# A change to a kernel

A Trainium2 kernel in raw Bass. Each change is traced through the code before it is run; then its result is given, and at the end why.

## The inputs

From the reference program:

~~~python
kernel_name = 'mk_decoder_postln_d1_seqx_r4_ed4d60'
~~~

The reference program's inputs, by name, type and shape:

~~~text
x: float32 [4, 512, 256]
ctx_1024: float32 [4, 512, 256]
L0_attn_Wq: float32 [256, 256]
L0_attn_Wk: float32 [256, 256]
L0_attn_Wv: float32 [256, 256]
L0_attn_Wo: float32 [256, 256]
L0_attn_gamma: float32 [16]
L0_ffn_weight: float32 [256, 256]
L0_ffn_bias: float32 [256]
~~~

## The kernel

This version passes the check below. Parts that the changes do not touch are left out, as marked.

~~~python
import concourse.bass as bass
from concourse import mybir
from contextlib import ExitStack
F32, F32R, BF16, I16 = mybir.dt.float32, mybir.dt.float32r, mybir.dt.bfloat16, mybir.dt.int16
ALU = mybir.AluOpType
ACT = mybir.ActivationFunctionType
AX = mybir.AxisListType
B, S, E, H = 4, 512, 256, 16
D = E // H
P = 128
T = S // P
C = E // P
HC = H // C
# ... lines 14 to 17 left out
TOP_AT = (slice(0, 2), slice(0, 3, 2))
REST_AT = (slice(2, 3), slice(1, 2))
NORM = BLOCKS * D
ROWS = NORM + 4
# ... lines 22 to 32 stand in the diff
def column(n):
    return 2 * (n % 2) + n % GROUP // 2
def stacked(n):
    g = n // GROUP
    return QUAD * (g // 2) + 2 * (n % GROUP // 2) + g % 2
def head(n):
    g = n // GROUP
    return HC * (g // 2) + 2 * column(n) + g % 2
def decoder_layer(nc, x, ctx_in, Wq, Wk, Wv, Wo, gamma, weight, bias, out):
    es = ExitStack()
    with es:
# ... lines 44 to 47 left out
        def sem(name):
            return es.enter_context(nc.semaphore(name))
# ... lines 50 to 65 left out
        clamp_lo = sb("clamp_lo", [P, H])
        clamp_hi = sb("clamp_hi", [P, H])
# ... lines 68 to 79 left out
        q_stack = sb("q_stack", [P, H // 2, S], F32R)
        k_stack = sb("k_stack", [P, H // 2, S], F32R)
        v_sb = sb("v_sb", [P, T, H, 2 * D])
        e_sb = sb("e_sb", [P, SLOTS, PACK])
        gram = sb("gram", [P, PACK])
        oT = sb("oT", [P, C, S])
        y = sb("y", [P, T, E])
        x1 = sb("x1", [P, T, E])
# ... lines 88 to 102 left out
        s_ps = [ps(f"s_ps{i}", [P, 2 * S]) for i in range(WAYS)]
        z_ps = ps("z_ps", [P, S])
        o_ps = ps("o_ps", [P, S])
        m_ps = [ps(f"m_ps{i}", [P, S]) for i in range(2)]
# ... lines 107 to 116 left out
        stack_ld = [sem(f"stack_ld{c}") for c in range(C)]
        norm_ld = [sem(f"norm_ld{c}") for c in range(C)]
# ... lines 119 to 143 left out
        exp_free = sem("exp_free")
        wo_mm = sem("wo_mm")
        xat_mm = sem("xat_mm")
# ... lines 147 to 153 left out
        exp_done = sem("exp_done")
        oT_act = sem("oT_act")
        cT_act = sem("cT_act")
        gram_act = sem("gram_act")
        v_act = sem("v_act")
# ... lines 159 to 164 left out
        clamped = sem("clamped")
        cT_dve = sem("cT_dve")
        added = sem("added")
        seen = sem("seen")
        normed = sem("normed")
        step = sem("step")
        amax_dve = sem("amax_dve")
        scale_dve = sem("scale_dve")
        wT_dve = sem("wT_dve")
        quant = sem("quant")
# ... lines 175 to 180 stand in the diff
        rstd_ready = sem("rstd_ready")
        biased = sem("biased")
        x2_quant = sem("x2_quant")
        x2_pool = sem("x2_pool")
# ... lines 185 to 207 left out
        TOP, NORMS = 0, 2
# ... lines 209 to 299 left out
        def _(pe):
            mm, tr = nc.tensor.matmul, nc.tensor.transpose
            def x_transposed(pb, c, close):
                pe.wait_ge(x_in_ld[pb], 16)
                if close:
                    pe.wait_ge(added, past(4 * (pb - 2) + c + 1))
                elif pb == 1:
                    pe.wait_ge(*((norm_rest, 1) if c == 0 else (x_parts, C + 1)))
                bank = o_ps if pb == 1 else m_ps[c]
                for t in range(T):
                    last = tr(bank[:, t * P:(t + 1) * P], x2b[:, T * pb + t, c * P:(c + 1) * P], ident[:])
                last.then_inc(xT_mm, 1)
# ... lines 312 to 341 left out
            def norms(pb):
                pe.wait_ge(squared, 4 * pb + 4)
                pe.wait_ge(rest_dve, 4 * pb + 4)
                for c in range(C):
                    for side in range(2):
                        at = 64 * c + 32 * side
                        last = mm(m_ps[1][at:at + 32, :], norm_w[:, c, :], square[:, 2 * c + side, :], start=True, stop=True)
                last.then_inc(norm_mm, 1)
# ... lines 350 to 400 left out
            def context_gram(n, i):
                if i == 0:
                    pe.wait_ge(cT_act, n + 1)
                    pe.wait_ge(cT_dve, n + 1)
                if i == 2:
                    pe.wait_ge(gram_act, 3 * n + 1)
                for j in ((0,), (1, 3), (2,))[i]:
                    w, at = S - P * j, CTX_AT[j] - i * S
                    for k in range(C):
                        last = mm(m_ps[i % 2][:, at:at + w], cT[:, k, j * P:(j + 1) * P],
                                  cT[:, k, j * P:S], start=(k == 0), stop=(k == C - 1))
                last.then_inc(gram_mm, 1)
            def product(dst, p, h, j):
                w, n = P * (j + 1), stacked(2 * p + h)
                rows = slice(HALF * h, HALF * h + ROWS)
                return mm(dst, k_stack[rows, n, j * P:(j + 1) * P], q_stack[rows, n, 0:w], start=True, stop=True)
            def distances(b, p, first=False):
# ... lines 418 to 434 left out
                product(z_ps[:, 2 * P:4 * P], p, 1, 1).then_inc(z_half, 1)
                if again:
                    pe.wait_ge(exp_done, SCORES * b + 3 * p)
                for h in range(2):
                    product(s_ps[1][:, h * S:h * S + 3 * P], p, h, 2)
                for h in range(2):
                    product(s_ps[1][:, h * S + 3 * P:(h + 1) * S], p, h, 0).then_inc(b_mm, 1)
                pe.wait_ge(z_half, HC * b + p + 1)
                product(z_ps[:, 0:2 * P], p, 0, 1).then_inc(z_mm, 1)
            def attend(b, g, js=(3, 2, 1, 0)):
                if js[0] == 3:
                    pe.wait_ge(masked, H * b + GROUP * (g + 1))
                    if g == 0:
                        pe.wait_ge(v_act, 2 * b + 2)
                        pe.wait_ge(oT_act, past(2 * b))
                    if g == 2:
                        pe.wait_ge(oT_act, past(2 * b + 1))
                for j in js:
                    w = P * (j + 1)
                    for n in range(GROUP * g, GROUP * g + GROUP):
                        slot, q = n % SLOTS, column(n)
                        last = mm(o_ps[32 * q:32 * q + 32, 0:w], v_sb[:, j, head(n), :], e_sb[:, slot, KEY_AT[j]:KEY_AT[j] + w],
                                  start=(g % 2 == 0 and j == 3), stop=(g % 2 == 1 and j == 0))
                if js[-1] == 0:
                    last.then_inc(exp_free, 1)
            def project_out(b, p, scores):
                if scores:
# ... lines 462 to 489 stand in the diff
                if p == 1:
                    pe.wait_ge(added, past(4 * b + 3))
                elif prep:
                    pe.wait_ge(squared, 4 * b + 9)
                    pe.wait_ge(rest_dve, 4 * b + 9)
                for t in rows or (2 * p, 2 * p + 1):
                    pe.wait_ge(normed, 8 * b + t + 1)
                    for j in range(t + 1):
                        at = CTX_AT[j] + P * (t - j)
                        last = mm(m_ps[0][:, (t % 2) * E:(t % 2 + 1) * E], gram[:, at:at + P], x1[:, j, :],
                                  start=(j == 0), stop=(j == t))
                if t % 2:
                    last.then_inc(xat_mm, 1)
            def x2_transposed(b):
                pe.wait_ge(normed, 8 * b + 8)
                for c in range(C):
                    for t in range(T):
                        last = tr(x2T_at[b][c][:, t * P:(t + 1) * P], x2[:, T * b + t, c * P:(c + 1) * P], ident[:])
                last.then_inc(x2T_mm, 1)
# ... lines 509 to 567 stand in the diff
            pe.wait_ge(const_pool, 1)
            warmed(26)
            x_transposed(0, 0, False)
            x_transposed(0, 1, False)
# ... lines 572 to 612 left out
            pe.wait_ge(oT_act, past(1))
            for c in range(C):
                for k in range(C):
                    last = tr(o_ps[:, c * E + k * P:c * E + (k + 1) * P], wn[:, k, c * P:(c + 1) * P], ident[:])
            last.then_inc(wT_mm, 1)
            context_gram(0, 0)
            context_gram(0, 1)
            context_gram(0, 2)
            pe.wait_ge(wT_dve, 1)
# ... lines 622 to 630 stand in the diff
            x2_transposed(2)
            idled(6, z_ps)
            pe.wait_ge(amax_column, 1)
# ... lines 634 to 636 left out
            mm(banks[4][:, 0:1], ones_row, top, start=True, stop=True).then_inc(amax_spread, 1)
# ... lines 638 to 640 left out
            def quantised(b):
                pe.wait_ge(*((x2_pool, 1) if b == 2 else (x2_quant, (1, 2, 0, 3)[b])))
                for n in (2 * b, 2 * b + 1):
                    for t in range(2):
                        at = (2 * n + t) % T * P
# ... lines 646 to 666 left out
        def _(act):
            act_fn = nc.scalar.activation
            def x_transposed(pb, c, following=False):
                act.wait_ge(xT_mm, 2 * pb + c + 1)
                if following:
                    act_fn(next_high[:, c, :], o_ps[:], ACT.Copy).then_inc(xT_act, 1)
                else:
                    act.wait_ge(v_mm, 2 * pb)
                    act_fn(xT_high[:, c, :], m_ps[c][:], ACT.Copy).then_inc(xT_act, 1)
# ... lines 676 to 697 left out
            def pieces(pb, u, bank, first=None):
                piece_1(pb, u, bank, first)
                square_of(pb, u, bank, early=first is not None)
            def norm_1(pb):
                act.wait_ge(norm_mm, pb + 1)
                act.wait_ge(norm_st, 64 * pb - 32)
                act_fn(n_piece[:, 0, :], m_ps[1][:], ACT.Copy).then_inc(norm1, 1)
            def norms_out(pb):
                act.wait_ge(norm_rest, pb + 1)
                act.wait_ge(norm_ld[1], 64 * pb)
                for c in range(C):
                    for w in range(2):
                        at = 64 * c + 32 * w
                        act.dma_start(norm_dram[w, c * HC:(c + 1) * HC], n_piece[at:at + HC].bitcast(F32)).then_inc(norm_st, 16)
            def norm_1_first(c):
                act.wait_ge((norm_first, norm_mm)[c], 1)
                rows = slice(HALF * c, HALF * c + HALF)
                dst = n_piece[rows, 0, :] if c else norm_pair[rows, :]
                act_fn(dst, o_ps[rows, :], ACT.Copy).then_inc((norm1_first, norm1)[c], 1)
            def place(p):
                act.wait_ge(k_placed, p + 1)
                act_fn(k_stack[:, stacked(2 * p), :], m_ps[0][:], ACT.Identity, bias=ones_at[:, 0:1]).then_inc(placed_act, 1)
            def exps(b, p, parts=(0, 1, 2)):
                slot = 2 * p % SLOTS
                for i in parts:
                    if i == 0:
                        if p % 2 == 0:
                            act.wait_ge(exp_free, 4 * b + p // 2 + 1)
                        act.wait_ge(a_mm, H * b + 2 * p + 2)
                        act_fn(e_sb[:, slot:slot + 2, 0:S], s_ps[0][:].rearrange("p (h s) -> p h s", h=2),
                               ACT.Exp).then_inc(exp_done, 1)
                    elif i == 1:
                        act.wait_ge(z_mm, HC * b + p + 1)
                        act_fn(e_sb[:, slot:slot + 2, 2 * S:PACK], z_ps[:].rearrange("p (h s) -> p h s", h=2),
                               ACT.Exp).then_inc(exp_done, 1)
                    else:
# ... lines 734 to 739 stand in the diff
                act_fn(oT[:, c, :], o_ps[:], ACT.Copy).then_inc(oT_act, 1)
            def ctx_transposed(pb):
                act.wait_ge(cT_mm, 2 * pb + 1)
                act.wait_ge(gram_mm, 3 * pb)
                act_fn(cT[:, 0, :], m_ps[0][:], ACT.Copy).then_inc(cT_act, 1)
            def context_gram(pb, n):
                if n == 0:
                    act.wait_ge(xat_mm, past(2 * pb))
                act.wait_ge(gram_mm, 3 * pb + n + 1)
                a, z = n * S, min(n * S + S, PACK)
                act_fn(gram[:, a:z], m_ps[n % 2][:, 0:z - a], ACT.Copy).then_inc(gram_act, 1)
            def values(pb, n, first=False):
                act.wait_ge(exp_free, 4 * pb + 2)
                act.wait_ge(v_mm, 2 * pb + n + 1)
                bank = o_ps if first else m_ps[n]
                for t in range(2):
                    dst = v_sb[:, 2 * n + t].rearrange("p (a r) (z d) -> p a r z d", r=2, z=2)
                    s = bank[:, t * E:(t + 1) * E].rearrange("p (a r d) -> p a r d", r=2, d=D)
# ... lines 758 to 805 stand in the diff
            w_top("wq", wq_in)
            w_top("wv", wv_in)
            pieces(0, 0, first_bank[0], 0)
# ... lines 809 to 843 left out
            exps(0, 6, (1, 2))
            ctx_transposed(0)
            heads_out(0, 0)
            exps(0, 7)
            context_gram(0, 0)
# ... lines 849 to 858 stand in the diff
                for c in range(C):
                    last = act_fn(x2_near[:, b, c], x2T_at[b][c], ACT.Copy, scale=fin[:, 2:3])
                last.then_inc(scaled, 1)
            def closing(n):
                act.wait_ge(shift_ready, n + 1)
                for t in range(2):
                    at = 2 * n + t
                    act_fn(x2b[:, at, :], closed[n][:, t * E:(t + 1) * E], ACT.Identity, bias=shift[:, at:at + 1],
                           scale=row_rstd[:, at:at + 1]).then_inc(normed, 1)
# ... lines 868 to 875 left out
        def _(dve):
# ... lines 877 to 881 left out
            def x_split(pb, c, following=False):
                dve.wait_ge(xT_act, 2 * pb + c + 1)
                bank, high, low = (o_ps, next_high, next_low) if following else (m_ps[c], xT_high, xT_low)
                nc.vector.tensor_tensor(low[:, c, :], bank[:], high[:, c, :].bitcast(F32), ALU.subtract).then_inc(x_parts, 1)
# ... lines 886 to 892 left out
            def rests(pb, u, bank):
                dve.wait_ge(piece1, 4 * pb + u + 1)
                scale = q_scale[:, u // 2:u // 2 + 1] if u % 2 == 1 else 1.0
                dve.wait_ge(squared, 4 * pb + u + 1)
                nc.vector.scalar_tensor_tensor(piece[:, u, 1, :], bank[:, 0:S], scale, piece[:, u, 0, :].bitcast(F32),
                                               ALU.mult, ALU.subtract).then_inc(rest_dve, 1)
            def norm_rests(pb):
                dve.wait_ge(norm1, pb + 1)
                nc.vector.tensor_tensor(n_piece[:, 1, :], m_ps[1][:], n_piece[:, 0, :].bitcast(F32), ALU.subtract).then_inc(norm_rest, 1)
            def norm_rests_first(c):
                dve.wait_ge((norm1_first, norm1)[c], 1)
                rows = slice(HALF * c, HALF * c + HALF)
# ... lines 905 to 907 left out
                else:
                    nc.vector.tensor_tensor(norm_pair[HALF:P, :], o_ps[rows, :], norm_pair[rows, :].bitcast(F32),
                                            ALU.subtract).then_inc(norm_pair_set, 1)
            def clamp(b, h):
                dve.wait_ge(exp_done, SCORES * b + 3 * (h // 2) + 3)
# ... lines 913 to 918 stand in the diff
                nc.vector.tensor_copy(cT[:, 1, :], m_ps[1][:]).then_inc(cT_dve, 1)
            def ln_add(b, n, p):
                dve.wait_ge((wo_mm, xat_mm)[n], past(2 * b + p + 1))
                res = x1[:, 2 * p:2 * p + 2, :] if n else x2b[:, bass.ds(T * b + 2 * p, 2), :]
# ... lines 923 to 949 stand in the diff
                    nc.vector.tensor_scalar(dst, y[:, t, :], mean, rstd[:, t:t + 1],
# ... lines 951 to 1012 stand in the diff
            def rounded(src, scale, tmp, t):
                for c in range(C):
                    last = nc.vector.scalar_tensor_tensor(t[:, c], src[c], scale, tmp[:, c], ALU.mult, ALU.add)
                return last
            nc.vector.memset(q_stack[:, QUAD:H // 2, :].bitcast(F32), 1.0).then_inc(ones_set, 1)
# ... lines 1018 to 1032 left out
            def place(p):
# ... lines 1034 to 1036 left out
                nc.vector.tensor_scalar(q_stack[:, stacked(2 * p), :], m_ps[1][:], ones_at[:, 1:2], None, ALU.add).then_inc(placed_dve, 1)
# ... lines 1038 to 1102 left out
            clamp(0, 12)
            clamp(0, 13)
            clamp(0, 14)
            clamp(0, 15)
# ... lines 1107 to 1115 stand in the diff
            dve.wait_ge(amax_row, 1)
            nc.vector.tensor_reduce(top, banks[5][0:1, 0:P], AX.X, ALU.max).then_inc(amax_top, 1)
            dve.wait_ge(amax_spread, 1)
            link(nc.vector.tensor_scalar(fin[:, 0:1], banks[4][:, 0:1], 1e-12, None, ALU.max))
# ... lines 1120 to 1134 left out
            def row_statistics(n):
                dve.wait_ge(ffn_mm, n + 1)
                nc.vector.bn_stats(row_stat[:, n, :], closed[n].rearrange("p (t e) -> p e t", e=E)).then_inc(row_stats, 1)
            def row_variance(n):
                rows = slice(2 * n, 2 * n + 2)
# ... lines 1140 to 1143 left out
            def shifted(n):
                rows = slice(2 * n, 2 * n + 2)
# ... lines 1146 to 1171 left out
        def _(pool):
            g = nc.gpsimd
            def mask(b, h):
                pool.wait_ge(clamped, H * b + h + 1)
                e = e_sb[:, h % SLOTS, :]
                blocks = e[:, 384:1280].rearrange("p (a f) -> p a f", f=P)[:, 0:7:3, :]
                g.affine_select(out=blocks, in_=blocks, compare_op=ALU.is_gt, fill=0.0, base=0,
                                pattern=[[0, 3], [-1, P]], channel_multiplier=1)
# ... lines 1180 to 1185 stand in the diff
                    blk = gram[:, CTX_AT[j]:CTX_AT[j] + P]
                    last = g.affine_select(out=blk, in_=blk, compare_op=ALU.is_ge, fill=0.0, base=0,
                                           pattern=[[1, P]], channel_multiplier=-1)
                last.then_inc(gram_masked, 1)
            def rstds(k, p):
                pool.wait_ge(var_ready, k + 1)
                g.tensor_tensor(rstd[:, 2 * p:2 * p + 2], var_eps[:, 2 * p:2 * p + 2], neg_half[:, 0:2], ALU.pow).then_inc(rstd_ready, 1)
            def biased_x2(b):
# ... lines 1194 to 1217 stand in the diff
                            pattern=[[-1, P]], channel_multiplier=1).then_inc(const_pool, 1)
            pool.wait_ge(const_pool, 1)
            g.memset(placing[:].bitcast(F32), 0.0).then_inc(placing_clear, 1)
# ... lines 1221 to 1224 left out
            for kind, blocks in ((TOP, (0, 1)), (TOP + 1, (0, 2))):
                for i in blocks:
                    dst = placing[:, kind].rearrange("p h (z f) -> p h z f", z=2)[:, :, :, i * D:(i + 1) * D]
                    g.tensor_copy(dst, src)
            for side in range(2):
                for i in range(2):
                    at = NORM + 2 * (1 - side) + i
                    src = ident[:, HALF * i + 32 * side:HALF * i + 32 * side + HC].rearrange("p (z h) -> p h z", z=2)
                    dst = placing[:, NORMS + side].rearrange("p h (z f) -> p h z f", z=2)[:, :, :, at]
                    last = g.tensor_copy(dst, src)
            last.then_inc(placing_set, 1)
            g.memset(k_stack[:, QUAD:H // 2, :].bitcast(F32), 1.0).then_inc(ones_set, 1)
            g.memset(v_sb[:], 0.0).then_inc(const_pool, 1)
            g.memset(neg_half[:], -0.5).then_inc(exp_free, 2)
            pool.wait_ge(amax_dve, 1)
            g.partition_all_reduce(fin[:, 1:2], amax[:, B + 1:B + 2], P, bass.bass_isa.ReduceOp.max).then_inc(amax_all, 1)
            pool.wait_ge(exp_free, 2)
# ... lines 1242 to 1253 left out
            mask(0, 9)
            mask(0, 10)
            mask(0, 11)
            mask(0, 12)
            mask(0, 13)
# ... lines 1259 to 1266 stand in the diff
                    pool.wait_ge(quant_parts, 3)
                    pool.wait_ge(magic_set, 4)
                    g.tensor_tensor(x2q[:, 2], total[:, 2], magic[:, 2], ALU.subtract).then_inc(x2_pool, 1)
                pool.wait_ge(var_ready, 4 * B + n + 1)
                g.tensor_tensor(row_rstd[:, rows], row_var[:, rows], neg_half[:, 0:2], ALU.pow).then_inc(rstd_ready, 1)
# ... lines 1272 to 1287 left out
~~~

## The check

Each version is built for the chip and then run in the instruction-level simulator with its race detector on. The run must end, and the outputs must be finite and agree with the reference within bounds. A version can fail by a data race, a semaphore race, a deadlock, NaN or inf, wrong values, a read of memory that it has not written, or a refusal by the build. The simulator fills memory that was never written with NaN and refuses most reads of bytes that still belong to an earlier tile.

## Change 1, to the kernel above

~~~diff
--- before.py
+++ after.py
@@ -22,11 +22,14 @@
 HALF = P // 2
 QUAD = HC // 2
 WAYS = 2
+LAST = B - 1
 SCORES = 3 * H // WAYS
 SLOTS = 8
 GROUP = 4
 PACK = 1280
 KEY_AT = {3: 0, 2: 512, 0: 896, 1: 1024}
+EARLY_AT = {3: 0, 2: S // 2, 1: S, 0: S + S // 2}
+LATE_AT = {3: EARLY_AT[0] + P, 2: EARLY_AT[0] + P + S // 2}
 CTX_AT = {0: 0, 1: 512, 3: 896, 2: 1024}
 def past(n):
     return n + 1
@@ -175,6 +178,12 @@
         shift_ready = sem("shift_ready")
         quant_parts = sem("quant_parts")
         row_stats = sem("row_stats")
+        early_mm = sem("early_mm")
+        late_mm = sem("late_mm")
+        early_exp = sem("early_exp")
+        late_exp = sem("late_exp")
+        early_free = sem("early_free")
+        late_free = sem("late_free")
         masked = sem("masked")
         gram_masked = sem("gram_masked")
         var_ready = sem("var_ready")
@@ -462,28 +471,66 @@
                     pe.wait_ge(v_act, 2 * b + 3 + p)
                 else:
                     pe.wait_ge(gram_act, 3 * B)
-                pe.wait_ge(oT_act, past(2 * b + 2))
+                pe.wait_ge(oT_act, past(2 * b + 2 if scores else 2 * b + 1 + p))
                 for t in (2 * p, 2 * p + 1):
                     for c in range(C):
                         last = mm(m_ps[p][:, (t % 2) * E:(t % 2 + 1) * E], oT[:, c, t * P:(t + 1) * P],
                                   wo_sb[:, c, :], start=(c == 0), stop=(c == C - 1))
                 last.then_inc(wo_mm, 1)
-            def attend_context_last(b):
-                pe.wait_ge(gram_masked, b + 1)
-                pe.wait_ge(normed, 8 * b + 2)
-                dst = (m_ps[0][:, 0:E], m_ps[0][:, E:2 * E], z_ps[:, 0:E], o_ps[:, 0:E])
-                for t in range(T):
-                    for j in range(min(t + 1, 2)):
-                        at = CTX_AT[j] + P * (t - j)
-                        last = mm(dst[t], gram[:, at:at + P], x1[:, j, :],
-                                  start=(j == 0), stop=(j == t))
-                    if t == 1:
-                        last.then_inc(xat_mm, 1)
-                pe.wait_ge(normed, 8 * b + 4)
-                for t, j in ((2, 2), (3, 2), (3, 3)):
+            def early_distances(p):
+                n = stacked(2 * p)
+                for tile, at, js in ((0, 0, (3, 2)), (1, S, (1, 0))):
+                    if p == 0:
+                        pe.wait_ge(exp_done, SCORES * LAST - 2 + 2 * tile)
+                    else:
+                        pe.wait_ge(early_exp, 2 * p - 1 + tile)
+                    for j in js:
+                        w, to = min(P * (j + 1), S // 2), EARLY_AT[j] - at
+                        for h in range(2):
+                            rows = slice(HALF * h, HALF * h + ROWS)
+                            last = mm(s_ps[tile][:, h * S + to:h * S + to + w], k_stack[rows, n, j * P:(j + 1) * P],
+                                      q_stack[rows, n, 0:w], start=True, stop=True)
+                    last.then_inc(early_mm, 1)
+            def late_distances(p):
+                n = stacked(2 * p)
+                if p < 2:
+                    pe.wait_ge(early_exp, H - 1 + p)
+                else:
+                    pe.wait_ge(late_exp, p - 1)
+                for j in (3, 2):
+                    w, to = P * (j - 1), LATE_AT[j] - LATE_AT[3]
+                    for h in range(2):
+                        rows = slice(HALF * h, HALF * h + ROWS)
+                        last = mm(s_ps[p % 2][:, h * S + to:h * S + to + w], k_stack[rows, n, j * P:(j + 1) * P],
+                                  q_stack[rows, n, S // 2:S // 2 + w], start=True, stop=True)
+                last.then_inc(late_mm, 1)
+            def half_attend(g, late):
+                bank, at, free = (z_ps, LATE_AT, late_free) if late else (o_ps, EARLY_AT, early_free)
+                pe.wait_ge(masked, H * (LAST + late) + GROUP * (g + 1))
+                if g == 0 and not late:
+                    pe.wait_ge(v_act, 2 * B)
+                    pe.wait_ge(oT_act, past(2 * LAST))
+                for j in ((3, 2) if late else (3, 2, 1, 0)):
+                    w, to = min(P * (j + 1 - 2 * late), S // 2), g // 2 * (S // 2)
+                    for n in range(GROUP * g, GROUP * g + GROUP):
+                        slot, q = n % SLOTS, column(n)
+                        last = mm(bank[32 * q:32 * q + 32, to:to + w], v_sb[:, j, head(n), :], e_sb[:, slot, at[j]:at[j] + w],
+                                  start=(g % 2 == 0 and j == 3), stop=(g % 2 == 1 and j == 2 * late))
+                last.then_inc(free, 1)
+            def context_block(dst, t, js):
+                for j in js:
                     at = CTX_AT[j] + P * (t - j)
-                    last = mm(dst[t], gram[:, at:at + P], x1[:, j, :], start=False, stop=(j == t))
-                last.then_inc(xat_mm, 1)
+                    last = mm(dst, gram[:, at:at + P], x1[:, j, :], start=(j == 0), stop=(j == t))
+                return last
+            def context_early():
+                pe.wait_ge(gram_masked, B)
+                pe.wait_ge(normed, 8 * LAST + 2)
+                context_block(m_ps[0][:, 0:E], 0, (0,))
+                context_block(m_ps[0][:, E:2 * E], 1, (0, 1)).then_inc(xat_mm, 1)
+            def context_late():
+                pe.wait_ge(normed, 8 * LAST + 6)
+                context_block(o_ps[:, 0:E], 2, (2,))
+                context_block(z_ps[:, 0:E], 3, (2, 3)).then_inc(xat_mm, 1)
             def attend_context(b, p, prep=False, rows=None):
                 if p == 0:
                     pe.wait_ge(gram_masked, b + 1)
@@ -509,59 +556,88 @@
             def idled(times, bank=s_ps[1]):
                 for _ in range(times):
                     tr(bank[:, 0:P], ident[:], ident[:])
-            def period(n, scores, prep):
-                if scores:
-                    distances(n, 0)
+            def period(n):
+                distances(n, 0)
                 attend(n - 1, 3)
-                if scores:
-                    values(n, 0)
-                    distances(n, 1)
-                    values(n, 1)
-                project_out(n - 1, 0, scores)
-                if scores:
-                    distances(n, 2)
-                project_out(n - 1, 1, scores)
-                if prep:
-                    x_transposed(n + 1, 0, True)
-                    x_transposed(n + 1, 1, True)
-                if scores:
-                    distances(n, 3)
-                    attend(n, 0)
-                if prep:
-                    project(n + 1, 0, m_ps[0])
-                if scores:
-                    distances(n, 4)
-                if prep:
-                    project(n + 1, 1, m_ps[1])
-                if scores:
-                    attend_context(n - 1, 0, prep)
-                else:
-                    idled(14)
-                    attend_context_last(n - 1)
-                if scores:
-                    distances(n, 5)
-                    attend(n, 1)
-                if prep:
-                    project(n + 1, 2, m_ps[1])
-                if scores:
-                    distances(n, 6)
-                if scores:
-                    attend_context(n - 1, 1, False, (2,))
-                if prep:
-                    project(n + 1, 3, m_ps[1])
-                if scores:
-                    attend_context(n - 1, 1, False, (3,))
-                    distances(n, 7)
-                if prep:
-                    norms(n + 1)
-                if scores:
-                    ctx_transposed(n, 0, prep)
-                    attend(n, 2, (3, 2))
-                    ctx_transposed(n, 1, prep)
-                    attend(n, 2, (1, 0))
-                    context_gram(n, 0)
-                    context_gram(n, 1)
-                    context_gram(n, 2)
+                values(n, 0)
+                distances(n, 1)
+                values(n, 1)
+                project_out(n - 1, 0, True)
+                distances(n, 2)
+                project_out(n - 1, 1, True)
+                x_transposed(n + 1, 0, True)
+                x_transposed(n + 1, 1, True)
+                distances(n, 3)
+                attend(n, 0)
+                project(n + 1, 0, m_ps[0])
+                distances(n, 4)
+                project(n + 1, 1, m_ps[1])
+                attend_context(n - 1, 0, True)
+                distances(n, 5)
+                attend(n, 1)
+                project(n + 1, 2, m_ps[1])
+                distances(n, 6)
+                attend_context(n - 1, 1, False, (2,))
+                project(n + 1, 3, m_ps[1])
+                attend_context(n - 1, 1, False, (3,))
+                distances(n, 7)
+                norms(n + 1)
+                ctx_transposed(n, 0, True)
+                attend(n, 2, (3, 2))
+                ctx_transposed(n, 1, True)
+                attend(n, 2, (1, 0))
+                context_gram(n, 0)
+                context_gram(n, 1)
+                context_gram(n, 2)
+            def last_period(n):
+                pe.wait_ge(norm_ld[0], 64 * n)
+                pe.wait_ge(stack_ld[0], 64 * n)
+                early_distances(0)
+                attend(n - 1, 3)
+                values(n, 0)
+                early_distances(1)
+                values(n, 1)
+                project_out(n - 1, 0, True)
+                early_distances(2)
+                project_out(n - 1, 1, True)
+                early_distances(3)
+                half_attend(0, False)
+                pe.wait_ge(norm_ld[1], 64 * (n + 1))
+                pe.wait_ge(stack_ld[1], 64 * (n + 1))
+                early_distances(4)
+                attend_context(n - 1, 0, False)
+                early_distances(5)
+                half_attend(1, False)
+                early_distances(6)
+                attend_context(n - 1, 1, False, (2,))
+                attend_context(n - 1, 1, False, (3,))
+                early_distances(7)
+                ctx_transposed(n, 0, False)
+                ctx_transposed(n, 1, False)
+                half_attend(2, False)
+                late_distances(0)
+                late_distances(1)
+                context_gram(n, 0)
+                context_gram(n, 1)
+                context_gram(n, 2)
+                half_attend(3, False)
+                late_distances(2)
+                late_distances(3)
+                half_attend(0, True)
+                late_distances(4)
+                project_out(n, 0, False)
+                late_distances(5)
+                half_attend(1, True)
+                late_distances(6)
+                late_distances(7)
+                half_attend(2, True)
+                context_early()
+                half_attend(3, True)
+                context_block(o_ps[:, 0:E], 2, (0, 1))
+                project_out(n, 1, False)
+                context_block(z_ps[:, 0:E], 3, (0, 1))
+                idled(6)
+                context_late()
             def warmed(times):
                 for _ in range(times):
                     tr(o_ps[:, 0:P], ident[:], ident[:])
@@ -622,9 +698,8 @@
             attend(0, 2)
             pe.wait_ge(wo_in, 16)
             for n in range(1, B - 1):
-                period(n, True, True)
-            period(B - 1, True, False)
-            period(B, False, False)
+                period(n)
+            last_period(LAST)
             x2_transposed(0)
             x2_transposed(1)
             pe.wait_ge(added, past(4 * B))
@@ -734,6 +809,26 @@
                         act.wait_ge(b_mm, H * b + 2 * p + 2)
                         act_fn(e_sb[:, slot:slot + 2, S:2 * S], s_ps[1][:].rearrange("p (h s) -> p h s", h=2),
                                ACT.Exp).then_inc(exp_done, 1)
+            def early_exps(p):
+                slot = 2 * p % SLOTS
+                if p % 2 == 0:
+                    act.wait_ge(*((exp_free, 4 * LAST + p // 2 + 1) if p < 4 else (early_free, p // 2 - 1)))
+                for tile, (a, z) in enumerate(((0, S), (S, LATE_AT[3]))):
+                    act.wait_ge(early_mm, 2 * p + tile + 1)
+                    act_fn(e_sb[:, slot:slot + 2, a:z], s_ps[tile][:].rearrange("p (h s) -> p h s", h=2)[:, :, 0:z - a],
+                           ACT.Exp).then_inc(early_exp, 1)
+            def late_exps(p):
+                slot = 2 * p % SLOTS
+                if p % 2 == 0 and p >= 4:
+                    act.wait_ge(late_free, p // 2 - 1)
+                act.wait_ge(late_mm, p + 1)
+                act_fn(e_sb[:, slot:slot + 2, LATE_AT[3]:PACK], s_ps[p % 2][:].rearrange("p (h s) -> p h s", h=2)[:, :, 0:PACK - LATE_AT[3]],
+                       ACT.Exp).then_inc(late_exp, 1)
+            def half_heads_out(late):
+                act.wait_ge((early_free, late_free)[late], GROUP)
+                act.wait_ge(wo_mm, past(2 * LAST))
+                act_fn(oT[:, :, S // 2 * late:S // 2 * (late + 1)], (o_ps, z_ps)[late][:].rearrange("p (c s) -> p c s", c=C),
+                       ACT.Copy).then_inc(oT_act, 1)
             def heads_out(b, c):
                 act.wait_ge(exp_free, 4 * b + 2 * c + 4)
                 act.wait_ge(wo_mm, past(2 * b))
@@ -758,48 +853,50 @@
                     for r in range(2):
                         last = act_fn(dst[:, :, r, r, :], s[:, :, r, :], ACT.Copy)
                 last.then_inc(v_act, 1)
-            def period(n, scores, prep):
-                if scores:
-                    exps(n, 0)
+            def period(n):
+                exps(n, 0)
                 heads_out(n - 1, 1)
-                if scores:
-                    values(n, 0)
-                    exps(n, 1)
-                    values(n, 1)
-                    exps(n, 2)
-                if prep:
-                    x_transposed(n + 1, 0)
-                    x_transposed(n + 1, 1)
-                if scores:
-                    exps(n, 3)
-                if prep:
-                    pieces(n + 1, 0, m_ps[0])
-                if scores:
-                    exps(n, 4)
-                if prep:
-                    pieces(n + 1, 1, m_ps[1])
-                if scores:
-                    exps(n, 5)
-                    heads_out(n, 0)
-                if prep:
-                    pieces(n + 1, 2, m_ps[1])
-                if scores:
-                    exps(n, 6)
-                if prep:
-                    pieces(n + 1, 3, m_ps[1])
-                if scores:
-                    exps(n, 7, (0,))
-                if prep:
-                    norm_1(n + 1)
-                if scores:
-                    exps(n, 7, (1, 2))
-                    ctx_transposed(n)
-                if prep:
-                    norms_out(n + 1)
-                if scores:
-                    context_gram(n, 0)
-                    context_gram(n, 1)
-                    context_gram(n, 2)
+                values(n, 0)
+                exps(n, 1)
+                values(n, 1)
+                exps(n, 2)
+                x_transposed(n + 1, 0)
+                x_transposed(n + 1, 1)
+                exps(n, 3)
+                pieces(n + 1, 0, m_ps[0])
+                exps(n, 4)
+                pieces(n + 1, 1, m_ps[1])
+                exps(n, 5)
+                heads_out(n, 0)
+                pieces(n + 1, 2, m_ps[1])
+                exps(n, 6)
+                pieces(n + 1, 3, m_ps[1])
+                exps(n, 7, (0,))
+                norm_1(n + 1)
+                exps(n, 7, (1, 2))
+                ctx_transposed(n)
+                norms_out(n + 1)
+                context_gram(n, 0)
+                context_gram(n, 1)
+                context_gram(n, 2)
+            def last_period(n):
+                early_exps(0)
+                heads_out(n - 1, 1)
+                values(n, 0)
+                early_exps(1)
+                values(n, 1)
+                for p in range(2, HC):
+                    early_exps(p)
+                ctx_transposed(n)
+                late_exps(0)
+                late_exps(1)
+                context_gram(n, 0)
+                context_gram(n, 1)
+                context_gram(n, 2)
+                half_heads_out(0)
+                for p in range(2, HC):
+                    late_exps(p)
+                half_heads_out(1)
             w_top("wk", wk_in)
             x_transposed(0, 0)
             x_transposed(0, 1)
@@ -849,10 +946,9 @@
             context_gram(0, 1)
             context_gram(0, 2)
             with act.Fori(1, B - 1) as n:
-                period(n, True, True)
-            period(B - 1, True, False)
-            period(B, False, False)
-            act.wait_ge(exp_free, 4 * B + 2)
+                period(n)
+            last_period(LAST)
+            act.wait_ge(late_free, GROUP)
             act.wait_ge(scale_dve, 2)
             def near(b):
                 act.wait_ge(x2T_mm, b + 1)
@@ -913,6 +1009,11 @@
                 e = e_sb[:, h % SLOTS, :]
                 nc.vector.tensor_scalar(e, e, clamp_hi[:, head(h):head(h) + 1], clamp_lo[:, head(h):head(h) + 1],
                                         ALU.min, ALU.max).then_inc(clamped, 1)
+            def half_clamp(h, late):
+                dve.wait_ge(*((late_exp, h // 2 + 1) if late else (early_exp, 2 * (h // 2) + 2)))
+                e = e_sb[:, h % SLOTS, LATE_AT[3]:PACK] if late else e_sb[:, h % SLOTS, 0:LATE_AT[3]]
+                nc.vector.tensor_scalar(e, e, clamp_hi[:, head(h):head(h) + 1], clamp_lo[:, head(h):head(h) + 1],
+                                        ALU.min, ALU.max).then_inc(clamped, 1)
             def ctx_transposed(pb):
                 dve.wait_ge(cT_mm, 2 * pb + 2)
                 dve.wait_ge(gram_mm, 3 * pb)
@@ -923,27 +1024,31 @@
                 rows = y[:, 2 * p:2 * p + 2, :]
                 nc.vector.tensor_tensor(rows, m_ps[p * (1 - n)][:].rearrange("p (t e) -> p t e", e=E),
                                         res, ALU.add).then_inc(added, 1)
-            def ln_add_last(b, n, p):
-                dve.wait_ge(xat_mm, past(2 * b + 2))
-                nc.vector.tensor_tensor(y[:, 2, :], z_ps[:, 0:E], x1[:, 2, :], ALU.add)
-                nc.vector.tensor_tensor(y[:, 3, :], o_ps[:, 0:E], x1[:, 3, :], ALU.add).then_inc(added, 1)
+            def ln_add_last():
+                dve.wait_ge(xat_mm, past(2 * B))
+                nc.vector.tensor_tensor(y[:, 2, :], o_ps[:, 0:E], x1[:, 2, :], ALU.add)
+                nc.vector.tensor_tensor(y[:, 3, :], z_ps[:, 0:E], x1[:, 3, :], ALU.add).then_inc(added, 1)
             def ln_stats(p):
                 rows = y[:, 2 * p:2 * p + 2, :].rearrange("p t e -> p e t")
                 nc.vector.bn_stats(stats[:, p, :], rows).then_inc(seen, 1)
             def ln_var(p):
                 nc.vector.tensor_scalar(var_eps[:, 2 * p:2 * p + 2], stats[:, p, 2:6:3], 1.0 / E, EPS,
                                         ALU.mult, ALU.add).then_inc(var_ready, 1)
-            def ln_sums(b, n, p, last=False):
-                k = 4 * b + 2 * n + p
-                (ln_add_last if last else ln_add)(b, n, p)
+            def ln_sums(b, n, p, k=None, last=False):
+                k = 4 * b + 2 * n + p if k is None else k
+                if last:
+                    ln_add_last()
+                else:
+                    ln_add(b, n, p)
                 dve.wait_ge(added, past(k + 1))
                 ln_stats(p)
                 dve.wait_ge(seen, k + 1)
                 ln_var(p)
-            def ln_out(b, n, p):
+            def ln_out(b, n, p, k=None):
+                k = 4 * b + 2 * n + p if k is None else k
                 if n == 0:
                     dve.wait_ge(xat_mm, past(2 * b))
-                dve.wait_ge(rstd_ready, 4 * b + 2 * n + p + 1)
+                dve.wait_ge(rstd_ready, k + 1)
                 for t in range(2 * p, 2 * p + 2):
                     mean = stats[:, p, 1 + 3 * (t % 2):2 + 3 * (t % 2)]
                     dst = x2[:, bass.ds(T * b + t, 1), :].rearrange("p a e -> p (a e)") if n else x1[:, t, :]
@@ -951,62 +1056,98 @@
                                             ALU.subtract, ALU.mult).then_inc(normed, 1)
             def largest(b, half=None):
                 at, many = (0, T) if half is None else (2 * half, 2)
-                dve.wait_ge(normed, 8 * b + 4 + at + many)
+                dve.wait_ge(normed, 8 * b + (8 if half is None else 4 + 4 * half))
                 nc.vector.tensor_reduce(amax[:, bass.ds(b + (half or 0), 1)], x2[:, bass.ds(T * b + at, many), :], AX.XY, ALU.max,
                                         apply_absolute_value=True).then_inc(amax_dve, 1)
-            def period(n, scores, prep):
-                if scores:
-                    clamp(n, 0)
-                    clamp(n, 1)
-                    clamp(n, 2)
+            def period(n):
+                clamp(n, 0)
+                clamp(n, 1)
+                clamp(n, 2)
                 ln_sums(n - 1, 0, 0)
-                if scores:
-                    clamp(n, 3)
+                clamp(n, 3)
                 ln_sums(n - 1, 0, 1)
-                if prep:
-                    x_split(n + 1, 0)
-                    x_split(n + 1, 1)
-                if scores:
-                    clamp(n, 4)
+                x_split(n + 1, 0)
+                x_split(n + 1, 1)
+                clamp(n, 4)
                 ln_out(n - 1, 0, 0)
                 ln_out(n - 1, 0, 1)
-                if scores:
-                    clamp(n, 5)
-                if prep:
-                    rests(n + 1, 0, m_ps[0])
-                if scores:
-                    clamp(n, 6)
-                    clamp(n, 7)
+                clamp(n, 5)
+                rests(n + 1, 0, m_ps[0])
+                clamp(n, 6)
+                clamp(n, 7)
                 ln_sums(n - 1, 1, 0)
-                if prep:
-                    rests(n + 1, 1, m_ps[1])
-                if scores:
-                    clamp(n, 8)
-                    clamp(n, 9)
-                    clamp(n, 10)
-                    clamp(n, 11)
-                if prep:
-                    rests(n + 1, 2, m_ps[1])
-                if scores:
-                    clamp(n, 12)
-                    clamp(n, 13)
-                if prep:
-                    rests(n + 1, 3, m_ps[1])
-                ln_sums(n - 1, 1, 1, not scores)
-                if prep:
-                    norm_rests(n + 1)
-                if scores:
-                    clamp(n, 14)
-                    ctx_transposed(n)
-                    clamp(n, 15)
+                rests(n + 1, 1, m_ps[1])
+                clamp(n, 8)
+                clamp(n, 9)
+                clamp(n, 10)
+                clamp(n, 11)
+                rests(n + 1, 2, m_ps[1])
+                clamp(n, 12)
+                clamp(n, 13)
+                rests(n + 1, 3, m_ps[1])
+                ln_sums(n - 1, 1, 1)
+                norm_rests(n + 1)
+                clamp(n, 14)
+                ctx_transposed(n)
+                clamp(n, 15)
                 ln_out(n - 1, 1, 0)
-                if not scores:
-                    largest(n - 1, 0)
                 ln_out(n - 1, 1, 1)
-                if scores:
-                    largest(n - 1)
-                else:
-                    largest(n - 1, 1)
+                largest(n - 1)
+            def last_period(n):
+                k = 4 * n
+                half_clamp(0, False)
+                half_clamp(1, False)
+                half_clamp(2, False)
+                ln_sums(n - 1, 0, 0)
+                half_clamp(3, False)
+                ln_sums(n - 1, 0, 1)
+                half_clamp(4, False)
+                half_clamp(5, False)
+                ln_out(n - 1, 0, 0)
+                ln_out(n - 1, 0, 1)
+                half_clamp(6, False)
+                half_clamp(7, False)
+                half_clamp(8, False)
+                half_clamp(9, False)
+                ln_sums(n - 1, 1, 0)
+                half_clamp(10, False)
+                half_clamp(11, False)
+                half_clamp(12, False)
+                half_clamp(13, False)
+                ln_sums(n - 1, 1, 1)
+                half_clamp(14, False)
+                half_clamp(15, False)
+                ctx_transposed(n)
+                half_clamp(0, True)
+                half_clamp(1, True)
+                half_clamp(2, True)
+                half_clamp(3, True)
+                ln_out(n - 1, 1, 0)
+                ln_out(n - 1, 1, 1)
+                half_clamp(4, True)
+                half_clamp(5, True)
+                half_clamp(6, True)
+                half_clamp(7, True)
+                dve.wait_ge(normed, 8 * n)
+                ln_sums(n, 0, 0, k)
+                half_clamp(8, True)
+                half_clamp(9, True)
+                ln_out(n, 0, 0, k)
+                half_clamp(10, True)
+                half_clamp(11, True)
+                half_clamp(12, True)
+                half_clamp(13, True)
+                half_clamp(14, True)
+                half_clamp(15, True)
+                ln_sums(n, 1, 0, k + 1)
+                largest(n - 1)
+                ln_out(n, 1, 0, k + 1)
+                ln_sums(n, 0, 1, k + 2)
+                ln_out(n, 0, 1, k + 2)
+                largest(n, 0)
+                ln_sums(n, 1, 1, k + 3, last=True)
+                ln_out(n, 1, 1, k + 3)
+                largest(n, 1)
             def magic_of(near, tmp):
                 link(nc.vector.tensor_scalar(tmp.bitcast(I16), near.bitcast(I16), 0x7F80, None, ALU.bitwise_and))
                 return nc.vector.tensor_scalar(tmp, tmp, 2.0 ** -6, 1.5 * 2.0 ** 20, ALU.max, ALU.mult)
@@ -1107,9 +1248,8 @@
             quantise_weight()
             dve.wait_ge(quant, 1)
             with dve.Fori(1, B - 1) as n:
-                period(n, True, True)
-            period(B - 1, True, False)
-            period(B, False, False)
+                period(n)
+            last_period(LAST)
             nc.vector.memset(ones_row, 1.0).then_inc(ones_row_set, 1)
             dve.wait_ge(amax_dve, B + 2)
             nc.vector.tensor_reduce(fin[:, 0:1], amax[:, 0:B + 1], AX.X, ALU.max).then_inc(amax_column, 1)
@@ -1180,6 +1320,12 @@
                 block0 = e[:, KEY_AT[0]:KEY_AT[0] + P]
                 g.affine_select(out=block0, in_=block0, compare_op=ALU.is_gt, fill=0.0, base=0,
                                 pattern=[[-1, P]], channel_multiplier=1).then_inc(masked, 1)
+            def half_mask(h, late):
+                pool.wait_ge(clamped, H * (LAST + late) + h + 1)
+                at = LATE_AT[3] + P if late else EARLY_AT[1] + P
+                blocks = e_sb[:, h % SLOTS, at:at + 2 * P].rearrange("p (a f) -> p a f", f=P)
+                g.affine_select(out=blocks, in_=blocks, compare_op=ALU.is_gt, fill=0.0, base=0,
+                                pattern=[[0, 2], [-1, P]], channel_multiplier=1).then_inc(masked, 1)
             def gram_mask(pb):
                 pool.wait_ge(gram_act, 3 * pb + 3)
                 for j in range(T):
@@ -1194,24 +1340,45 @@
                 pool.wait_ge(normed, 8 * b + 8)
                 g.tensor_tensor(x2b[:, bass.ds(T * b, T), :], x2[:, bass.ds(T * b, T), :], bias_bc[:].rearrange("p (a e) -> p a e", a=1).to_broadcast([P, T, E]),
                                 ALU.add).then_inc(biased, 1)
-            def period(n, scores):
-                if scores:
-                    mask(n, 0)
-                    mask(n, 1)
-                    mask(n, 2)
-                    mask(n, 3)
+            def period(n):
+                mask(n, 0)
+                mask(n, 1)
+                mask(n, 2)
+                mask(n, 3)
                 rstds(4 * n - 4, 0)
                 rstds(4 * n - 3, 1)
-                if scores:
-                    for h in range(4, 14):
-                        mask(n, h)
+                for h in range(4, 14):
+                    mask(n, h)
                 rstds(4 * n - 2, 0)
                 rstds(4 * n - 1, 1)
-                if scores:
-                    mask(n, 14)
-                    mask(n, 15)
-                    gram_mask(n)
+                mask(n, 14)
+                mask(n, 15)
+                gram_mask(n)
                 biased_x2(n - 1)
+            def last_period(n):
+                for h in range(4):
+                    half_mask(h, False)
+                rstds(4 * n - 4, 0)
+                rstds(4 * n - 3, 1)
+                for h in range(4, 14):
+                    half_mask(h, False)
+                rstds(4 * n - 2, 0)
+                rstds(4 * n - 1, 1)
+                half_mask(14, False)
+                half_mask(15, False)
+                for h in range(4):
+                    half_mask(h, True)
+                gram_mask(n)
+                for h in range(4, 8):
+                    half_mask(h, True)
+                rstds(4 * n, 0)
+                for h in range(8, H):
+                    half_mask(h, True)
+                rstds(4 * n + 1, 0)
+                biased_x2(n - 1)
+                rstds(4 * n + 2, 1)
+                rstds(4 * n + 3, 1)
+                biased_x2(n)
             g.memset(ident[:], 0.0).then_inc(const_step, 1)
             pool.wait_ge(const_step, 1)
             g.affine_select(out=ident[:], in_=ident[:], compare_op=ALU.not_equal, fill=1.0, base=0,
@@ -1259,8 +1426,9 @@
             mask(0, 14)
             mask(0, 15)
             gram_mask(0)
-            for n in range(1, B + 1):
-                period(n, n < B)
+            for n in range(1, LAST):
+                period(n)
+            last_period(LAST)
             for n in range(B * T // 2):
                 rows = slice(2 * n, 2 * n + 2)
                 if n == 2:
~~~

### Trace

1. Hunks in diff order.
 - Constants LAST=3, EARLY_AT={3:0,2:256,1:512,0:768}, LATE_AT={3:896,2:1152}.
 - Six semaphores: early/late mm, exp, free.
 - PE: project_out's oT_act wait; early_distances/late_distances (s_ps[0..1], q_stack, k_stack); half_attend (o_ps, z_ps); context_block/early/late (m_ps[0], o_ps, z_ps); `period` without flags; `last_period`.
 - ACT: early_exps, late_exps, half_heads_out, `last_period`; the exp_free wait at the end becomes late_free.
 - DVE: half_clamp, ln_add_last with o_ps/z_ps exchanged, an explicit `k`, largest's wait, `last_period`.
 - Pool: half_mask, `last_period`.

2. Does the new packing cover the same blocks? Early queries 0..255: widths for j=3,2,1,0 are 256,256,256,128, filling 0:896. Late queries 256..511: j=3 takes 256 and j=2 takes 128, filling 896:1280=PACK. Diagonals: early j=1 at 640, j=0 at 768, and half_mask takes two blocks from `EARLY_AT[1] + P`=640. Late j=3 diagonal at 1024, j=2 at 1152, and the mask starts at 1024. All four are covered.

3. s_ps layout. Head h starts at h*512, so each head has its own bank. Tile 0 writes 0:256 and 256:512; tile 1 and late write 0:256 and 256:384. ACT reads 512 or 384, exactly what was written. The two heads use row tiles 0 and 64; the Trainium skill's PSUM page says different row tiles may not write one bank at once. Here h selects the bank, so they never meet.

4. Is s_ps free on reuse? For p=0 the waits are exp_done 70 and 72; exps emits s_ps[0], z_ps, s_ps[1], so the last three of 72 are 70, 71, 72. Correct, and 72 also frees z_ps. p=1 waits 1 and 2, p=7 waits 13 and 14. late_distances(0) waits early_exp 15, (1) waits 16, (2) waits late_exp 1, (7) waits 6: each is the preceding reader of that tile.

5. e_sb slots. early_exps p=0 waits exp_free 13 and p=2 waits 14; the semaphore starts at 2 and three blocks add 12, ending at 14, so both are reachable after attend(2,3). p=4 and 6 wait early_free 1 and 2. Could late_exps(0), with only late_mm, overwrite a live region? Columns 896:1280 were last read by block 2, behind exp_free 14, already observed on ACT; early heads use only 0:896. p=4 and 6 wait late_free 1 and 2.

6. half_attend flags. Columns q are 0,2,1,3 for a group. g=0 starts at j=3 over 0:256, g=1 accumulates, g=2 starts over 256:512. Does that second start damage 0:256? The skill's PSUM page says first_mm clears bits across the bank and quadrant but not data; g=0,1 are complete there, so the values stay. All 512 columns are written before half_heads_out. o_ps is free at oT_act 7, which heads_out(2,1) supplies.

7. Output projection. half_heads_out(0) gives oT_act 8 and covers query tiles 0 and 1; project_out(3,0) waits past(7)=8 and reads those. p=1 waits 9. m_ps is protected by gram_act 12. oT overwriting waits wo_mm past(6)=7, after project_out(2,1).

8. Context blocks. context_early waits normed 26, supplied by ln_out(3,0,0), which follows the DVE read of m_ps[0]. Partial o_ps for t=2 starts after PE saw oT_act 8, so ACT has left o_ps. Partial z_ps for t=3 starts after project_out(3,1) saw 9, so ACT has left z_ps. idled(6) uses s_ps[1], whose last reader late_exps(7) lies behind masked 80. Nothing else starts in o_ps or z_ps before context_late adds j=2 and 2,3. ln_add_last reads o_ps for row 2 and z_ps for row 3, matching.

9. Layer-norm counters. In LAST the order is (0,0),(1,0),(0,1),(1,1), with k=12,13,14,15. Pool calls rstds 12,p0; 13,p0; 14,p1; 15,p1: the same order. normed climbs 26,28,30,32. context_late waits 30, after ln_out(3,0,1). largest(3,0) waits 28, reached by ln_out(3,1,0), which writes x2 tiles 0 and 1. added climbs to 17=past(16); xat_mm waits past(7)=8 and past(8)=9, one increment each. rstd[:,0:2] reuse by Pool is behind var_ready from DVE after the previous ln_out.

10. Cycle search, early half. PE half_attend(0) needs masked 52: clamp 3 follows ln_sums(2,0,0), whose wo_mm 6 comes from project_out before early_distances(2). early_exps(4) needs early_free 1, ahead of early_distances(4) on PE. attend_context(2,0) needs ln_out after clamp 5, needing early_exp 6 only. ctx_transposed on PE follows early_distances(7), so clamps 14 and 15 can finish before DVE's copy.

11. Cycle search, late half. Pool gram_mask needs gram_act 12; ACT context_gram comes after late_exps(1), and PE issues late_distances(0,1) before context_gram. half_attend(3) early needs masked 64, ahead of gram_mask. half_heads_out(0) needs early_free 4, then late_exps(2) feeds late_distances(4). Late masks 4..7 give 72. ln_sums(3,0,0) needs project_out(3,0), issued earlier. half_attend(2,True) needs 76: clamps 8..11 surround ln_out(3,0,0), whose rstd 12 sits before mask 8 on Pool. context_early then releases ln_sums(3,1,0), after clamp 15. No cycle appears.

12. Stack-load waits: `norm_ld[0], 64 * n` for p<4 and `norm_ld[1], 64 * (n + 1)` from p=4. stacked(2p) is 0..3 for p<4 and 4..7 after, matching c. The different totals agree with norm_st 64*pb-32 (block 0 stores only side c=1). The stack_ld increments are left out.

13. Remaining risk: a hidden wait on exp_free, exp_done or a_mm above their smaller new totals; the one printed, `act.wait_ge(exp_free, 4 * B + 2)`, was replaced. PE's hidden ctx_transposed waits keep their arguments.

14. The riskiest new access is the z_ps partial context block while ACT drains z_ps; project_out(3,1)'s wait `past(2 * b + 2 if scores else 2 * b + 1 + p)`=9 closes it. No fault was found, so the forecast is a pass.

Verdict before the run: it passes the check (chance of passing: 86 in 100).

### Result

The version passed the check.

## Why change 1 passed

A near version failed with a data race:

~~~text
RaceCondition: Single-core race (core 0)
WRITE(y) without proper synchronization with prior op READ(y) which is DVE instruction #191, but this WRITE is only synchronized with DVE instructions through #190.
Prior Instruction I-2640 : DVE TensorScalarPtr wait:S[rstd_ready]>=11 out=[dt.float32@x2_set+2048:[[4096, 128], [1, 256]]] in=[dt.float32@y_set:[[1024, 128], [1, 256]], dt.float32@stats_set+1:[[12, 128], [1, 1]], dt.float32@rstd_set:[[4, 128], [1, 1]]] op0=AluOpType.subtract reverse0=False op1=AluOpType.mult reverse1=False apply_transpose=False is_tensor_scalar_addr=False is_scalar_tensor_tensor=False is_tensor_tensor_scan=False negate_second_output=False  update:S[normed]++1
[cut]
~~~

From that version to this one:

~~~diff
--- before.py
+++ after.py
@@ -1129,4 +1129,5 @@
                 half_clamp(6, True)
                 half_clamp(7, True)
+                dve.wait_ge(normed, 8 * n)
                 ln_sums(n, 0, 0, k)
                 half_clamp(8, True)
~~~

The fragile place is `y`, one buffer used by every layer norm. `ln_out(2, 1, 0)` reads `y[:, t, :]`, and `ln_sums(3, 0, 0)` then rewrites `y[:, 0:2, :]` through `ln_add`, both on DVE. The kernel before the change ended each `period` that had scores with `largest(n - 1)`, whose wait for b=2 was 8·2+4+0+4 = 24, ahead of the next write. The change moves `largest(n - 1)` behind `ln_sums(n, 1, 0, k + 1)`, so that protection left with it. `dve.wait_ge(normed, 8 * n)` puts it back: 8·3 = 24 is every `normed` increment of blocks 0 to 2.

The near version lacks only that line. Its message names the earlier read, a DVE TensorScalarPtr with `wait:S[rstd_ready]>=11`, so k=10=4·2+2, and output offset 2048=4·2·256: `ln_out(2, 1, 0)`, t=0. The write is known to follow DVE only through #190. That is likely `half_clamp(3, True)`, which reaches DVE again through `masked` 68, `half_attend(0, True)`, `project_out(3, 0)` and `wo_mm`.

The rule, that a DVE write needs synchronization with an earlier DVE read of the same bytes, comes from the message. The Trainium skill's VectorE page states and measures the read-after-write case; this reversed case is not run on a chip.

The trace in hindsight. The forecast was right. The trace never tested the reuse of `y`: step 1 leaves out the added `normed` wait, and step 14 names `z_ps` as riskiest, though the near run broke on `y`. Step 9 came nearest but settled only counters and `rstd` reuse, the latter with "behind var_ready from DVE after the previous ln_out". For the reads of `y` by `ln_out(2, 1, 0)`, the `normed` wait at 24 is what shows them complete; for `ln_out(3, 0, 0)` it is the wait for `normed` 26 in `context_early`, which reaches DVE through `xat_mm`. Steps 12 and 13 rested partly on left-out lines (first-block stores, hidden waits); the pass settles those doubts for the simulator.

To carry over. When a change moves a block that carried a semaphore wait, as `largest` did here, check which later write to a reused buffer relied on that wait, even when both accesses are on the same VectorE queue.
